# A change to a kernel

A Trainium2 kernel in raw Bass. Each change is traced through the code before it is run; then its result is given, and at the end why.

## The inputs

The reference program's inputs, by name, type and shape:

~~~text
x: float32 [4, 1024, 512]
cond_1024: float32 [4, 512]
mask_BxS_bf1: bool [4, 1024]
L0_cond_torus_dist: float32 [1, 1024, 1024]
L0_cond_ln1_g: float32 [512]
L0_cond_ln1_b: float32 [512]
L0_cond_Wqkv: float32 [512, 1536]
L0_cond_Wout: float32 [512, 512]
L0_cond_torus_scale: float32 [16]
L0_cond_ln2_g: float32 [512]
L0_cond_ln2_b: float32 [512]
L0_cond_W1: float32 [512, 2048]
L0_cond_b1: float32 [2048]
L0_cond_W2: float32 [2048, 512]
L0_cond_b2: float32 [512]
L0_cond_Wt: float32 [512, 1024]
L0_cond_bt: float32 [1024]
L1_cond_g1: float32 [512]
L1_cond_w_ada1: float32 [1024, 512]
L1_cond_b_ada1: float32 [1024]
L1_cond_w_qkv: float32 [1536, 512]
L1_cond_b_qkv: float32 [1536]
L1_cond_w_proj: float32 [512, 512]
L1_cond_b_proj: float32 [512]
L1_cond_g2: float32 [512]
L1_cond_w_ada2: float32 [1024, 512]
L1_cond_b_ada2: float32 [1024]
L1_cond_w_fc1: float32 [2048, 512]
L1_cond_b_fc1: float32 [2048]
L1_cond_w_fc2: float32 [512, 2048]
L1_cond_b_fc2: float32 [512]
~~~

## The kernel

This version passes the check below. Parts that the changes do not touch are left out, as marked.

~~~python
from contextlib import ExitStack
import concourse.bass as bass
from concourse import mybir
F32, F32R, BF16, U8 = mybir.dt.float32, mybir.dt.float32r, mybir.dt.bfloat16, mybir.dt.uint8
ACT, ALU, AX = mybir.ActivationFunctionType, mybir.AluOpType, mybir.AxisListType
P = 128
B, L, D, H, F = 4, 1024, 512, 16, 2048
HD = D // H
T = B * L
DC, FC, LT = D // P, F // P, L // P
BLK = 512
NBLK, TPB = T // BLK, BLK // P
NT = T // P
INV_SQRT_HD = float(HD) ** -0.5
LN_EPS, RMS_EPS, Q_EPS = 1e-5, 1e-6, 1e-5
ROUND = 12582912.0
# ... lines 17 to 20 left out
    def up(self, by=1):
        self.n += by
        return self.h, by
class Engine:
    def __init__(self, e, own):
        self.e, self.own, self.seen = e, own, {}
    def wait_ge(self, sem, value):
        value += sem.base
        if value > self.seen.get(sem, 0):
            self.e.wait_ge(sem.h, value)
            self.seen[sem] = value
    def settle(self):
        self.wait_ge(self.own, self.own.n - self.own.base)
class Ring:
    def __init__(self, bufs):
        self.bufs, self.n, self.freed, self.at = bufs, 0, [()] * len(bufs), {}
    def take(self, eng, key, *freed):
        k = self.n % len(self.bufs)
        self.n += 1
        for sem, value in self.freed[k]:
            eng.wait_ge(sem, value)
        self.freed[k] = freed
        self.at[key] = self.bufs[k]
        return self.bufs[k]
class Loads:
    def __init__(self, bufs, sems):
        self.bufs, self.sems, self.n, self.freed, self.at = bufs, sems, 0, [()] * len(bufs), {}
    def take(self, eng, key, n_dma, *freed):
        k = self.n % len(self.bufs)
        self.n += 1
        for sem, value in self.freed[k]:
            eng.wait_ge(sem, value)
        self.freed[k] = freed
        self.at[key] = self.bufs[k], self.sems[k], self.sems[k].n - self.sems[k].base + 16 * n_dma
        return self.bufs[k], self.sems[k]
    def ready(self, eng, key):
        buf, sem, value = self.at[key]
        eng.wait_ge(sem, value)
        return buf
# ... lines 60 to 62 left out
    def room(self, eng, i):
        k, before = i % len(self.bufs), i // len(self.bufs)
        eng.wait_ge(self.sems[k], 16 * self.n_dma * before)
        return self.bufs[k]
    def of(self, i):
        k = i % len(self.bufs)
        return self.bufs[k], self.sems[k]
    def done(self, eng):
        for sem in self.sems:
            eng.wait_ge(sem, sem.n - sem.base)
# ... lines 73 to 77 left out
        self.sp = Engine(nc.sync, self.new_sem())
# ... lines 79 to 83 left out
        self.K, self.nc, self.name, self.sems, self.n = K, K.nc, name, [], 0
# ... lines 85 to 92 left out
    def sem(self):
        s = self.K.spare.pop(0) if self.K.spare else self.K.new_sem()
        s.base = s.n
        self.sems.append(s)
        return s
    def sb(self, name, shape, dt=F32):
        return self.ctx.enter_context(self.nc.sbuf_tensor(f"{name}", shape, dt))
    def ps(self, name, shape, dt=F32):
        return self.ctx.enter_context(self.nc.psum_tensor(f"{name}", shape, dt))
    def ring(self, name, n, shape, dt=F32):
        return Ring([self.sb(f"{name}{i}", shape, dt) for i in range(n)])
    def ps_ring(self, name, n, shape, dt=F32):
        return Ring([self.ps(f"{name}{i}", shape, dt) for i in range(n)])
    def loads(self, name, n, shape, dt=F32):
        return Loads([self.sb(f"{name}{i}", shape, dt) for i in range(n)], [self.sem() for _ in range(n)])
    def stores(self, name, n, shape, dt=F32, n_dma=1):
        return Stores([self.sb(f"{name}{i}", shape, dt) for i in range(n)], [self.sem() for _ in range(n)], n_dma)
# ... lines 110 to 113 left out
    nc, a, pe, dve, act, pool, sp = K.nc, K.a, K.pe, K.dve, K.act, K.pool, K.sp
# ... lines 115 to 119 left out
        hi = [S.sb(f"hThi{i}", [P, DC, BLK], F32R) for i in range(2)]
        lo = [S.sb(f"hTlo{i}", [P, DC, BLK], F32R) for i in range(2)]
# ... lines 122 to 124 left out
        qst = S.stores("qstage", 4, [P, 2, BLK], F32R, 2)
        vst = S.stores("vstage", 2, [P, D])
        ps_r = S.ps_ring("pA", 7, [P, BLK])
# ... lines 128 to 133 left out
        s_var, s_pow, s_x, s_turned, s_hT, s_hi, s_lo = (S.sem() for _ in range(7))
        s_mm, s_qhi, s_qlo, s_v = (S.sem() for _ in range(4))
        x_rows = a["x"].rearrange("b l d -> (b l) d")
        N_CONST = 7
        def load_x(i):
            x, s = xs.take(sp, i, 1, (s_turned, DC * (i + 1)))
            nc.sync.dma_start(x[:], x_rows[i * BLK:(i + 1) * BLK, :].rearrange("(t p) d -> p t d", p=P)).then_inc(*s.up(16))
# ... lines 141 to 169 left out
        def turn(i):
            x = xs.at[i][0]
            pe.wait_ge(s_x, i + 1)
            for c in range(DC):
                ps = ps_r.take(pe, ("turned", i, c), (s_hT, DC * i + c + 1))
                for t in range(TPB):
                    op = nc.tensor.transpose(ps[:, t * P:(t + 1) * P], x[:, t, c * P:(c + 1) * P], K.ident[:])
                op.then_inc(*s_turned.up())
# ... lines 178 to 266 left out
        def low_half(i):
            dve.wait_ge(s_hi, i + 1)
            if i >= 2:
                dve.wait_ge(s_mm, (2 * DC + TPB) * (i - 1))
            nc.vector.tensor_tensor(lo[i % 2][:], hT[:], hi[i % 2][:], ALU.subtract).then_inc(*s_lo.up())
# ... lines 272 to 323 left out
PAIR, GRP = 2, 4
QW = L // 4
HALF = LT // 2
# ... lines 327 to 330 left out
    nc, a, pe, dve, act, pool, sp = K.nc, K.a, K.pe, K.dve, K.act, K.pool, K.sp
    bias = lay == 0
# ... lines 333 to 341 left out
        pT = [S.sb(f"PT{n_}{i}", [P, LT, L]) for i in range(2)]
# ... lines 343 to 347 left out
        pt_r = S.ps_ring(f"pt{n_}", 3, [P, HALF, P])
# ... lines 349 to 430 left out
        def turn(s):
            sn = sn_b[s % 5]
            pe.wait_ge(s_exp, s + 1)
            for g in range(2):
                ps = pt_r.take(pe, ("turn", s, g), copied(s, g))
                for i in range(HALF):
                    op = nc.tensor.transpose(ps[:, i, :], sn[:, (g * HALF + i) * P:(g * HALF + i + 1) * P], K.ident[:])
                op.then_inc(*s_turn.up())
# ... lines 439 to 541 left out
def rstd_start(K, v, var, scale, eps, s_var):
    K.nc.vector.tensor_scalar(v, var, scale, eps, ALU.mult, ALU.add).then_inc(*s_var.up())
def rstd_pow(K, r, v, s_pow):
    K.nc.gpsimd.tensor_tensor(r, v, K.mhalf[:, 0:1], ALU.pow).then_inc(*s_pow.up())
def rstd_end(K, v, r, t):
    nc, dve = K.nc, K.dve
    nc.vector.tensor_scalar(t, r, r, v, ALU.mult, ALU.mult).then_inc(*dve.own.up())
    dve.settle()
    nc.vector.tensor_scalar(t, t, -0.5, 1.5, ALU.mult, ALU.add).then_inc(*dve.own.up())
    dve.settle()
    nc.vector.tensor_tensor(r, r, t, ALU.mult).then_inc(*dve.own.up())
    dve.settle()
SRC = {"qkv": "w_qkvT", "proj": "w_projT", "fc1": "w_fc1T", "fc2": "w_fc2T", "ada1": "w_ada1T", "ada2": "w_ada2T"}
SHAPE = {"qkv": (D, 3 * D), "proj": (D, D), "fc1": (D, F), "fc2": (F, D), "ada1": (D, 2 * D), "ada2": (D, 2 * D)}
# ... lines 556 to 558 left out
    rows, cols = SHAPE[n]
# ... lines 560 to 565 left out
    nc, a, pe, dve, act, pool, sp = K.nc, K.a, K.pe, K.dve, K.act, K.pool, K.sp
    outer = ExitStack()
    with outer:
        sb = lambda name, shape, dt=F32: outer.enter_context(nc.sbuf_tensor(name, shape, dt))
# ... lines 570 to 574 left out
def stage_outproj(K, w1h, w1l, w2h, w2l, raw_b):
    nc, a, pe, dve, act, pool, sp = K.nc, K.a, K.pe, K.dve, K.act, K.pool, K.sp
    with Stage(K, "C") as S:
# ... lines 578 to 580 left out
        o_l, x_l = S.loads("oC", 3, [P, D]), S.loads("xC", 4, [P, D])
# ... lines 582 to 585 left out
        st = [S.sb(f"statC{i}", [P, 12]) for i in range(4)]
        hT = [S.sb(f"hTC{i}", [P, DC, P]) for i in range(2)]
        hi, lo = S.stores("hChi", 3, [P, DC, P], F32R), S.stores("hClo", 3, [P, DC, P], F32R)
# ... lines 589 to 591 left out
        s_To, s_oh, s_ol, s_mm, s_x, s_var, s_pow, s_xh, s_Tx, s_hT, s_hi, s_lo, s_xb = (S.sem() for _ in range(13))
# ... lines 593 to 597 left out
        def load_w(j):
            src, _, _, kc, n = pieces_w[j]
            buf, s = raw.take(sp, j, 1, (s_wlo, j + 1))
            nc.sync.dma_start(buf[:].rearrange("p (c n) -> p c n", n=n), src.rearrange("(c p) n -> p c n", p=P)).then_inc(*s.up(16))
        def split_hi(j):
            _, hi_w, _, _, n = pieces_w[j]
            buf = raw.ready(act, j)
            nc.scalar.activation(hi_w, buf[:].rearrange("p (c n) -> p c n", n=n), ACT.Copy).then_inc(*s_whi.up())
        def split_lo(j):
            _, hi_w, lo_w, _, n = pieces_w[j]
            dve.wait_ge(s_whi, j + 1)
            nc.vector.tensor_tensor(lo_w, raw.at[j][0][:].rearrange("p (c n) -> p c n", n=n), hi_w, ALU.subtract).then_inc(*s_wlo.up())
        def load_tile(i):
            rows = slice(i * P, (i + 1) * P)
# ... lines 612 to 615 left out
        def sync_program():
# ... lines 617 to 622 left out
            for s in range(NT + 4):
# ... lines 624 to 632 left out
                if 0 <= s - 4 < NT:
                    i = s - 4
                    rows = slice(i * P, (i + 1) * P)
# ... lines 636 to 641 left out
        def tensor_program():
            for s in range(NT + 4):
                if s < NT:
                    ps, o = po_r.take(pe, s, (s_ol, s + 1)), o_l.ready(pe, s)
# ... lines 646 to 648 left out
                if 0 <= s - 1 < NT:
                    i = s - 1
                    ps = pm_r.take(pe, i, (s_x, i + 1))
# ... lines 652 to 657 left out
                if 0 <= s - 3 < NT:
                    i = s - 3
                    ps = px_r.take(pe, i, (s_hT, i + 1))
# ... lines 661 to 664 left out
        def scalar_program():
            split_hi(0)
            split_hi(1)
            for s in range(NT + 4):
# ... lines 669 to 675 left out
                if 0 <= s - 3 < NT:
# ... lines 677 to 681 left out
                    for c in range(DC):
                        op = nc.scalar.activation(hT[i % 2][:, c, :], px_r.at[i][:, c * P:(c + 1) * P], ACT.Identity,
                                                  bias=b2[:, c:c + 1], scale=g2[:, c:c + 1])
                    op.then_inc(*s_hT.up())
        def vector_program():
# ... lines 687 to 721 left out
        def gpsimd_program():
# ... lines 723 to 740 left out
def stage_fc0(K, w1h, w1l, w2h, w2l, raw_b):
    nc, a, pe, dve, act, pool, sp = K.nc, K.a, K.pe, K.dve, K.act, K.pool, K.sp
    LAG = 2
    with Stage(K, "M") as S:
# ... lines 745 to 752 left out
        x_l = S.loads("xM", 4, [P, D])
# ... lines 754 to 764 left out
        s_asum, s_tot, s_totr, s_tern, s_raw, s_cn, s_cT, s_cq, s_ada, s_emb, s_embr = (S.sem() for _ in range(11))
# ... lines 766 to 772 left out
        at = {}
        n_raw = n_tern = 0
        for kind, i, n, c, piece in work:
# ... lines 776 to 782 left out
        def load_h2(i):
            cols = slice(i * BLK, (i + 1) * BLK)
# ... lines 785 to 787 left out
        def sync_work(kind, i, n, c, piece):
# ... lines 789 to 799 left out
            rows, cols, wide = piece
# ... lines 801 to 805 left out
        def sync_store(kind, i, n, c, piece):
            if kind != "tern" or n.startswith("ada"):
                return
            rows, cols, wide = piece
# ... lines 810 to 814 left out
        def sync_program():
# ... lines 816 to 821 left out
            for u in range(N_STEP):
# ... lines 823 to 832 left out
                if f == 4:
                    for t in range(TPB):
                        rows = slice(i * BLK + t * P, i * BLK + (t + 1) * P)
# ... lines 836 to 844 left out
        def store_x2(i):
            for t in range(TPB):
                rows = slice(i * BLK + t * P, i * BLK + (t + 1) * P)
# ... lines 848 to 853 left out
        def fc1(u):
            i, f = divmod(u, FC)
            h, l = hi_l.ready(pe, i), lo_l.ready(pe, i)
            ps = pf_r.take(pe, u, (s_gf, u + 1))
# ... lines 858 to 903 left out
        def scalar_program():
            act.wait_ge(s_b1, 16)
            for u in range(N_STEP):
# ... lines 907 to 914 left out
                nc.scalar.activation(gh[u % 3][:], gf[u % 2][:], ACT.Copy).then_inc(*s_gh.up())
        def vector_work(kind, i, n, c, piece):
            q = [m for _, m in TERN_ORDER].index(n)
            if kind == "sum":
                buf = raw.ready(dve, (kind, n, c))
                if c == 0 and q:
                    dve.wait_ge(s_tot, q)
                nc.vector.tensor_reduce(asum[:, c:c + 1], buf[:], AX.X, ALU.add, apply_absolute_value=True).then_inc(*s_asum.up())
                dve.wait_ge(s_asum, s_asum.n - s_asum.base)
                nc.vector.engine_nop().then_inc(*s_raw.up())
            elif kind == "mean":
                rows, cols = SHAPE[n]
                w = K.wmean[:, i:i + 1]
                dve.wait_ge(s_tot, q + 1)
                nc.vector.tensor_reduce(w, misc[:, 0:len(pieces(n))], AX.X, ALU.add).then_inc(*s_totr.up())
                dve.wait_ge(s_totr, q + 1)
                nc.vector.tensor_scalar(w, w, 1.0 / (rows * cols), Q_EPS, ALU.mult, ALU.max).then_inc(*dve.own.up())
                dve.settle()
                nc.vector.reciprocal(wsc[:], w).then_inc(*dve.own.up())
                dve.settle()
            elif kind == "tern":
                buf, k = raw.ready(dve, (kind, n, c)), at["store", n, c]
                nc.vector.tensor_scalar(buf[:], buf[:], wsc[:], ROUND, ALU.mult, ALU.add).then_inc(*dve.own.up())
                dve.settle()
                nc.vector.tensor_scalar(buf[:], buf[:], ROUND, 1.0, ALU.subtract, ALU.min).then_inc(*dve.own.up())
                dve.settle()
# ... lines 941 to 946 left out
                nc.vector.tensor_scalar(tern.of(k)[0][:], buf[:], -1.0, None, ALU.max).then_inc(*s_tern.up())
                dve.wait_ge(s_tern, k + 1)
                nc.vector.engine_nop().then_inc(*s_raw.up())
            else:
# ... lines 951 to 953 left out
                for r in half_rows:
                    nc.vector.tensor_scalar(ct2[r, j:j + 1], cm2[r, :], K.wmean[r, i:i + 1], 1.0 / 127.0, ALU.mult, ALU.mult).then_inc(*dve.own.up())
                dve.settle()
                for half, r in enumerate(half_rows):
                    nc.vector.scalar_tensor_tensor(cn2[r, :], misc[r, :], ct2[r, j:j + 1], cn2[r, :],
                                                   ALU.mult, ALU.add).then_inc(*s_embr.up())
                    dve.wait_ge(s_embr, 2 * j + half + 1)
                    nc.vector.tensor_scalar(cn2[r, :], cn2[r, :], 1.0 if half == 0 else 0.0, None, ALU.add).then_inc(*s_emb.up())
        tern_of = {k: (n, c) for (kind, n, c), k in at.items() if kind == "store"}
# ... lines 963 to 966 left out
            dve.wait_ge(sem, 16 * before)
        def vector_program():
            dve.wait_ge(s_cond, 32)
            for r in half_rows:
                nc.vector.tensor_reduce(cm2[r, :], cn2[r, :], AX.X, ALU.max, apply_absolute_value=True).then_inc(*dve.own.up())
            dve.settle()
            for r in half_rows:
                nc.vector.tensor_scalar(cm2[r, :], cm2[r, :], Q_EPS, None, ALU.max).then_inc(*dve.own.up())
            dve.settle()
            nc.vector.reciprocal(cs[:], cm).then_inc(*dve.own.up())
            dve.settle()
            nc.vector.tensor_scalar(cs[:], cs[:], 127.0, None, ALU.mult).then_inc(*dve.own.up())
            dve.settle()
            nc.vector.tensor_scalar(cn, cn, cs[:, 0:1], ROUND, ALU.mult, ALU.add).then_inc(*dve.own.up())
            dve.settle()
            nc.vector.tensor_scalar(cn, cn, ROUND, 127.0, ALU.subtract, ALU.min).then_inc(*s_cn.up())
            dve.wait_ge(s_cT, 1)
            nc.vector.tensor_copy(cqT[:], misc[:, 0:DC * B].rearrange("p (c b) -> p c b", b=B)).then_inc(*s_cq.up())
            for u in range(N_STEP + LAG):
                if u < N_STEP:
                    dve.wait_ge(s_gh, u + 1)
                    if u >= 3:
                        dve.wait_ge(s_f2, TPB * (u - 2))
                    nc.vector.tensor_tensor(gl[u % 3][:], gf[u % 2][:], gh[u % 3][:], ALU.subtract).then_inc(*s_gl.up())
                i, f = divmod(u - LAG, FC)
                if u >= LAG and f == FC - 1:
                    for t in range(TPB):
                        x = x_l.ready(dve, (i, t))
                        dve.wait_ge(s_f2, TPB * (u - LAG) + t + 1)
                        nc.vector.tensor_tensor(x[:], pacc[t][:], x[:], ALU.add).then_inc(*s_x2.up())
                    dve.wait_ge(s_bpb, 16)
                    for t in range(TPB):
                        k = TPB * i + t
                        dve.wait_ge(s_x2, k + 1)
                        if k:
                            dve.wait_ge(s_xbst, 16 * k)
                        nc.vector.tensor_tensor(xb2[:], x_l.at[i, t][0][:], bpb[:], ALU.add).then_inc(*s_xb.up())
                if u < len(work):
                    vector_work(*work[u])
        sync_program()
# ... lines 1007 to 1012 stand in the diff
    nc.sync.dma_start(gg[:], K.a[f"L1_cond_g{i}"].partition_broadcast(P)).then_inc(*s_g.up(16))
    def load(b):
        nc.sync.dma_start(G[:, b, :], K.emb_s[i][b, 0, :].partition_broadcast(P)).then_inc(*s_b[b].up(16))
        nc.sync.dma_start(Sh[:, b, :], K.emb_s[i][b, 1, :].partition_broadcast(P)).then_inc(*s_b[b].up(16))
    def ready(b, s_G):
        K.pool.wait_ge(s_g, 16)
        K.pool.wait_ge(s_b[b], 32)
        nc.gpsimd.tensor_tensor(G[:, b, :], G[:, b, :], gg[:], ALU.mult).then_inc(*s_G.up())
    return G, Sh, load, ready
def step_of(K, src, step, sc, s_step):
    nc, dve = K.nc, K.dve
    nc.vector.tensor_reduce(step, src, AX.X, ALU.max, apply_absolute_value=True).then_inc(*dve.own.up())
    dve.settle()
    nc.vector.tensor_scalar(step, step, Q_EPS, 1.0 / 127.0, ALU.max, ALU.mult).then_inc(*dve.own.up())
    dve.settle()
    nc.vector.reciprocal(sc, step).then_inc(*s_step.up())
# ... lines 1029 to 1227 stand in the diff
    with Stage(K, "F") as S:
        wp, w1, w2 = S.sb("wtproj", [P, DC, D], BF16), S.sb("wtfc1", [P, DC, F], BF16), S.sb("wtfc2", [P, FC, D], BF16)
        brow, braw, blow = S.sb("browF", [3, F], F32R), S.sb("brawF", [3, F]), S.sb("blowF", [3, F], F32R)
        bf2, winv = S.sb("bf2", [P, D]), S.sb("winv", [P, 1])
        o_l, x_l = S.loads("oF", 3, [P, D]), S.loads("xF", 4, [P, D])
        x3 = [S.sb(f"x3F{i}", [P, D]) for i in range(4)]
        xo = S.stores("xoF", 8, [P, D])
        jo, jx = [S.sb(f"joF{i}", [P, D]) for i in range(2)], [S.sb(f"jxF{i}", [P, D]) for i in range(2)]
        junk = S.sb("sqF", [P, D])
        xn = [S.sb(f"xnF{i}", [P, D]) for i in range(3)]
        oq, xq = [S.sb(f"oqF{i}", [P, D], BF16) for i in range(2)], [S.sb(f"xqF{i}", [P, D], BF16) for i in range(2)]
        oT, xT = [S.sb(f"oTF{i}", [P, DC, P], BF16) for i in range(2)], [S.sb(f"xTF{i}", [P, DC, P], BF16) for i in range(2)]
        rc, rT = [S.sb(f"rcF{i}", [P, 3], F32R) for i in range(2)], [S.sb(f"rTF{i}", [3, P], F32R) for i in range(2)]
        sm = [S.sb(f"smF{i}", [P, 16]) for i in range(12)]
        h = [S.sb(f"hF{i}", [P, F]) for i in range(3)]
        hq = [S.sb(f"hqF{i}", [P, F], BF16) for i in range(2)]
        hT = [S.sb(f"hTF{i}", [P, FC, P], BF16) for i in range(2)]
        pw = [S.ps(f"pwF{i}", [P, 2 * D]) for i in range(2)]
        px, ph = S.ps("pxF", [P, 2 * D], BF16), S.ps("phF", [P, 2 * D], BF16)
        pp, p2 = S.ps("ppF", [P, D]), S.ps("p2F", [P, D])
        s_wp, s_w1, s_b1, s_w2, s_g, s_brow, s_blow, s_row, s_bf2 = (S.sem() for _ in range(9))
        s_ada = [S.sem() for _ in range(B)]
        s_so, s_jo, s_oq, s_To, s_oT, s_pp, s_x3, s_sq, s_rs, s_xb, s_G = (S.sem() for _ in range(11))
        s_xg, s_sx, s_jx, s_rc, s_xq, s_Tx, s_xT, s_f1, s_ga, s_gb = (S.sem() for _ in range(10))
        s_sh, s_jh, s_hq, s_Th, s_hT, s_f2, s_y = (S.sem() for _ in range(7))
        out_rows = K.out.rearrange("b l d -> (b l) d")
        TAIL = 7
        def col(i, c):
            return sm[i % 12][:, c:c + 1]
        def load_tile(i):
            rows = slice(i * P, (i + 1) * P)
            o, s = o_l.take(sp, i, 1, (s_jo, i + 1))
            nc.sync.dma_start(o[:], K.o_s[rows, :]).then_inc(*s.up(16))
            x, s = x_l.take(sp, i, 1, (s_x3, i + 1))
            nc.sync.dma_start(x[:], K.x2b_s[rows, :]).then_inc(*s.up(16))
        load_tile(0)
        nc.sync.dma_start(wp[:], K.tern_s["proj"].rearrange("(c p) n -> p c n", p=P)).then_inc(*s_wp.up(16))
        G, Sh, load_b, ready_b = load_ada(K, S, 2, s_g, s_ada)
        def sync_program():
            load_b(0)
            load_tile(1)
            nc.sync.dma_start(braw[:], a["L1_cond_b_fc1"].partition_broadcast(3)).then_inc(*s_b1.up(16))
            nc.sync.dma_start(w1[:], K.tern_s["fc1"].rearrange("(c p) n -> p c n", p=P)).then_inc(*s_w1.up(16))
            load_tile(2)
            nc.sync.dma_start(bf2[:], a["L1_cond_b_fc2"].partition_broadcast(P)).then_inc(*s_bf2.up(16))
            sp.wait_ge(s_blow, 1)
            nc.sync.dma_start(brow[1:2, :].bitcast(F32), blow[1:2, :].bitcast(F32)).then_inc(*s_row.up(16))
# ... lines 1275 to 1277 left out
            for s in range(NT + TAIL):
                if s + 3 < NT:
                    load_tile(s + 3)
                if 0 <= s - 6 < NT:
                    i = s - 6
                    buf, sem = xo.of(i)
                    sp.wait_ge(s_y, i + 1)
                    nc.sync.dma_start(out_rows[i * P:(i + 1) * P, :], buf[:]).then_inc(*sem.up(16))
            xo.done(sp)
        def turn_o(i):
# ... lines 1288 to 1290 left out
            if i >= 2:
                pe.wait_ge(s_xT, i - 1)
            for c in range(DC):
                op = nc.tensor.transpose(px[:, c * P:(c + 1) * P], oq[i % 2][:, c * P:(c + 1) * P], K.identb[:])
            op.then_inc(*s_To.up())
        def project(i):
            pe.wait_ge(s_wp, 16)
            pe.wait_ge(s_oT, i + 1)
            if i >= 1:
                pe.wait_ge(s_x3, i)
            for d in range(DC):
                op = nc.tensor.matmul(pp[:], oT[i % 2][:, d, :], wp[:, d, :], start=d == 0, stop=d == DC - 1)
            op.then_inc(*s_pp.up())
        def turn_x(i):
            pe.wait_ge(s_xq, i + 1)
            pe.wait_ge(s_rc, i + 1)
            pe.wait_ge(s_oT, min(i + 2, NT))
            if i >= 1:
                pe.wait_ge(s_xT, i)
            for c in range(DC):
                nc.tensor.transpose(px[:, c * P:(c + 1) * P], xq[i % 2][:, c * P:(c + 1) * P], K.identb[:])
            nc.tensor.transpose(px[0:3, D:D + 2 * P].bitcast(F32), rc[i % 2][:].bitcast(F32), K.ident[:]).then_inc(*s_Tx.up())
        def fc1(i, n):
            pe.wait_ge(s_w1, 16)
            pe.wait_ge(s_row, 16)
            pe.wait_ge(s_xT, i + 1)
            if i >= 1:
                pe.wait_ge((s_ga, s_gb)[n], i)
            for g in range(2):
                cols = slice((2 * n + g) * D, (2 * n + g + 1) * D)
                for d in range(DC):
                    nc.tensor.matmul(pw[n][:, g * D:(g + 1) * D], xT[i % 2][:, d, :], w1[:, d, cols], start=d == 0, stop=False)
# ... lines 1323 to 1369 left out
        def square(i):
            act.wait_ge(s_x3, i + 1)
            act.wait_ge(s_sq, i)
            nc.scalar.activation(junk[:], x3[i % 4][:], ACT.Square, accum_out=col(i, 3)).then_inc(*s_sq.up())
        def round_x(i):
            act.wait_ge(s_sx, i + 1)
            if i >= 2:
                act.wait_ge(s_xq, i - 1)
            nc.scalar.activation(jx[i % 2][:], xn[i % 3][:], ACT.Identity, scale=col(i, 8), bias=K.round[:]).then_inc(*s_jx.up())
        def copy_xT(i):
            act.wait_ge(s_Tx, i + 1)
            if i >= 2:
                act.wait_ge(s_f1, 2 * (i - 1))
            nc.scalar.activation(rT[i % 2][:], px[0:3, D:D + 2 * P].bitcast(F32), ACT.Copy)
            nc.scalar.activation(xT[i % 2][:], px[:, 0:D].rearrange("p (c q) -> p c q", q=P), ACT.Copy).then_inc(*s_xT.up())
# ... lines 1385 to 1420 left out
        def largest(src, dst):
            nc.vector.tensor_reduce(dst, src, AX.X, ALU.max, apply_absolute_value=True).then_inc(*dve.own.up())
        def step(i, c):
            dve.settle()
            nc.vector.tensor_scalar(col(i, c), col(i, c), Q_EPS, 1.0 / 127.0, ALU.max, ALU.mult).then_inc(*dve.own.up())
            dve.settle()
            return nc.vector.reciprocal(col(i, c + 1), col(i, c))
        def scale(i, dst, src, m):
# ... lines 1429 to 1434 left out
        def quantise(dst, src):
            return nc.vector.tensor_scalar(dst[:], src[:], ROUND, 127.0, ALU.subtract, ALU.min)
# ... lines 1437 to 1444 left out
        def times_g(i):
            b = i * P // L
            dve.wait_ge(s_G, b + 1)
            dve.wait_ge(s_x3, i + 1)
            if i >= 3:
                dve.wait_ge(s_jx, i - 2)
            nc.vector.tensor_tensor(xn[i % 3][:], x3[i % 4][:], G[:, b, :], ALU.mult).then_inc(*s_xg.up())
        def normalise(i):
            dve.wait_ge(s_rs, i + 1)
            dve.wait_ge(s_xg, i + 1)
            nc.vector.scalar_tensor_tensor(xn[i % 3][:], xn[i % 3][:], col(i, 5), Sh[:, i * P // L, :], ALU.mult, ALU.add).then_inc(*dve.own.up())
# ... lines 1456 to 1476 left out
        def vector_program():
# ... lines 1478 to 1526 left out
        def inverse_root(i):
# ... lines 1528 to 1538 left out
        def gpsimd_program():
            for i in range(NT):
                if i % LT == 0:
                    ready_b(i // LT, s_G)
                inverse_root(i)
                pool.wait_ge(s_bf2, 16)
                pool.wait_ge(s_x3, i + 1)
                buf = xo.room(pool, i)
                nc.gpsimd.tensor_tensor(buf[:], x3[i % 4][:], bf2[:], ALU.add).then_inc(*s_xb.up())
# ... lines 1548 to 1555 left out
        K = Kernel(nc, top, a, out)
        def scratch(name, shape, dt=F32):
            return nc.dram_tensor(name, shape, dt, kind="Internal").ap()
        K.qk_s = {(w, p): scratch(f"s_{w}{p}", (D, T)) for w in "qk" for p in ("hi", "lo")}
        K.v_s, K.o_s = scratch("s_v", (T, D)), scratch("s_o", (T, D))
        K.x1_s, K.x2_s, K.x2b_s = (scratch("s_" + n, (T, D)) for n in ("x1", "x2", "x2b"))
        K.h2_s = {p: scratch(f"s_h2{p}", (D, T)) for p in ("hi", "lo")}
        K.tern_s = {n: scratch("s_t" + n, SHAPE[n], BF16) for n in ("qkv", "proj", "fc1", "fc2")}
        K.emb_s = {i: scratch(f"s_emb{i}", (B, 2, D)) for i in (1, 2)}
        sb = lambda name, shape, dt=F32: top.enter_context(nc.sbuf_tensor(name, shape, dt))
        K.ident, K.identb, K.ones = sb("ident", [P, P]), sb("identb", [P, P], BF16), sb("ones", [P, P])
        K.G0, K.B0, K.ascale = sb("G0", [P, DC, B]), sb("B0", [P, DC, B]), sb("ascale", [P, H])
        K.cpad, K.mhalf = sb("cpad", [B, L], F32R), sb("mhalf", [P, TPB])
        K.round, K.wmean = sb("round", [P, 1]), sb("wmean", [P, 6])
# ... lines 1570 to 1596 left out
~~~

## The check

Each version is built for the chip and then run in the instruction-level simulator with its race detector on. The run must end, and the outputs must be finite and agree with the reference within bounds. A version can fail by a data race, a semaphore race, a deadlock, NaN or inf, wrong values, a read of memory that it has not written, or a refusal by the build. The simulator fills memory that was never written with NaN and refuses most reads of bytes that still belong to an earlier tile.

## Change 1, to the kernel above

~~~diff
--- before.py
+++ after.py
@@ -1007,6 +1007,39 @@
         tensor_program()
         scalar_program()
         vector_program()
+PIECES = ((0, 0), (0, 1), (0, 2), (1, 0), (1, 1), (2, 0))
+def bias_rows(K, S, name, n, s_raw, s_split, s_row):
+    nc, dve, sp = K.nc, K.dve, K.sp
+    rows, rest = S.sb("brow" + name, [6, n], BF16), S.sb("brest" + name, [6, n])
+    second, third = S.sb("bp2" + name, [6, n], BF16), S.sb("bp3" + name, [6, n], BF16)
+    def load(src):
+        nc.sync.dma_start(rest[:], src.partition_broadcast(6)).then_inc(*s_raw.up(16))
+    def split():
+        dve.wait_ge(s_raw, 16)
+        nc.vector.tensor_copy(rows[:], rest[:]).then_inc(*dve.own.up())
+        dve.settle()
+        nc.vector.tensor_tensor(rest[:], rest[:], rows[:], ALU.subtract).then_inc(*dve.own.up())
+        dve.settle()
+        nc.vector.tensor_copy(second[:], rest[:]).then_inc(*dve.own.up())
+        dve.settle()
+        nc.vector.tensor_tensor(third[:], rest[:], second[:], ALU.subtract).then_inc(*s_split.up())
+    def place():
+        sp.wait_ge(s_split, 1)
+        for row, (_, piece) in enumerate(PIECES):
+            if piece:
+                nc.sync.dma_start(rows[row:row + 1, :], (None, second, third)[piece][row:row + 1, :]).then_inc(*s_row.up(16))
+    return rows, load, split, place
+def inverse_pieces(K, rc, left, sc, winv, s_rc):
+    nc, pool = K.nc, K.pool
+    nc.gpsimd.tensor_scalar(left, sc, winv, 1.0, ALU.mult, ALU.mult).then_inc(*pool.own.up())
+    pool.settle()
+    nc.gpsimd.tensor_copy(rc[:, 0:3], left.to_broadcast([P, 3])).then_inc(*pool.own.up())
+    pool.settle()
+    nc.gpsimd.tensor_tensor(left, left, rc[:, 0:1], ALU.subtract).then_inc(*pool.own.up())
+    pool.settle()
+    nc.gpsimd.tensor_copy(rc[:, 3:5], left.to_broadcast([P, 2])).then_inc(*pool.own.up())
+    pool.settle()
+    nc.gpsimd.tensor_tensor(rc[:, 5:6], left, rc[:, 3:4], ALU.subtract).then_inc(*s_rc.up())
 def load_ada(K, S, i, s_g, s_b):
     nc, sp = K.nc, K.sp
     G, Sh, gg = S.sb(f"Gada{i}", [P, B, D]), S.sb(f"Sada{i}", [P, B, D]), S.sb(f"gada{i}", [P, D])
@@ -1029,199 +1062,223 @@
 def stage_qkv1(K):
     nc, a, pe, dve, act, pool, sp = K.nc, K.a, K.pe, K.dve, K.act, K.pool, K.sp
     with Stage(K, "D") as S:
-        wq = S.sb("wtqkv", [P, DC, 3 * D], BF16)
-        bT, bqT, bvb = S.sb("bqkT", [P, 2 * DC]), S.sb("bqT", [P, DC]), S.sb("bvb", [P, D])
-        x_l = S.loads("xD", 6, [P, D])
-        xn, jk = [S.sb(f"xnD{i}", [P, D]) for i in range(4)], [S.sb(f"jkD{i}", [P, D]) for i in range(3)]
+        wq, winv = S.sb("wtqkv", [P, DC, 3 * D], BF16), S.sb("winvD", [P, 1])
+        x_l = S.loads("xD", 8, [P, D])
+        xn, jx = [S.sb(f"xnD{i}", [P, D]) for i in range(4)], [S.sb(f"jxD{i}", [P, D]) for i in range(2)]
         junk = S.sb("sqD", [P, D])
-        xq = [S.sb(f"xqD{i}", [P, D], BF16) for i in range(3)]
-        sm = [S.sb(f"smD{i}", [P, 8]) for i in range(8)]
-        dg = [S.sb(f"dgD{i}", [P, P]) for i in range(3)]
-        xT = [S.sb(f"xTD{i}", [P, DC, BLK], BF16) for i in range(3)]
-        tb = [S.sb(f"TbD{i}", [P, 2, BLK]) for i in range(2)]
-        dq = [S.sb(f"dqD{i}", [P, TPB]) for i in range(3)]
-        tm = [S.sb(f"tmD{i}", [P, BLK]) for i in range(3)]
-        qst, vst = S.stores("qstageD", 4, [P, 2, BLK], F32R, 2), S.stores("vstageD", 2, [P, D])
-        ps_r, pt_r, pb = S.ps_ring("pD", 4, [P, BLK]), S.ps_ring("ptD", 2, [P, DC * P], BF16), [S.ps(f"pbD{i}", [P, BLK]) for i in range(2)]
-        s_w, s_b, s_g, s_sq, s_var, s_pow, s_xn, s_xm, s_step, s_jk, s_xq, s_dq, s_dg = (S.sem() for _ in range(13))
-        s_T, s_xT, s_bc, s_tb, s_mm, s_tm, s_qhi, s_qlo, s_v, s_G, s_bq = (S.sem() for _ in range(11))
+        xq = [S.sb(f"xqD{i}", [P, D], BF16) for i in range(2)]
+        xT = [S.sb(f"xTD{i}", [P, DC, P], BF16) for i in range(2)]
+        rc, rT = [S.sb(f"rcD{i}", [P, 6], BF16) for i in range(2)], [S.sb(f"rTD{i}", [6, P], BF16) for i in range(2)]
+        sm = [S.sb(f"smD{i}", [P, 16]) for i in range(16)]
+        row = {w: [S.sb(f"{w}rowD{i}", [P, D]) for i in range(2)] for w in "qk"}
+        st = {w: S.stores(w + "stD", 2, [P, 2, DC, BLK], F32R, 2) for w in "qk"}
+        vst = S.stores("vstD", 4, [P, D])
+        px = S.ps("pxD", [P, 2 * D], BF16)
+        pr, pT = {w: S.ps(f"p{w}D", [P, D]) for w in "qkv"}, {w: S.ps(f"pT{w}D", [P, DC, P]) for w in "qk"}
+        s_w, s_g, s_braw, s_split, s_row, s_winv, s_G = (S.sem() for _ in range(7))
         s_ada = [S.sem() for _ in range(B)]
-        N_GRP = 2 * DC + TPB
-        TAIL = 9
+        s_sq, s_rs, s_xg, s_xn, s_sx, s_jx, s_dq, s_rc, s_xq, s_Tx, s_xT, s_v = (S.sem() for _ in range(12))
+        s_m, s_e, s_T, s_hi, s_lo = ({w: S.sem() for w in "qkv"} for _ in range(5))
+        TAIL = 8
+        factor = {"q": -INV_SQRT_HD, "k": 1.0}
+        brow, load_bias, split_bias, place_bias = bias_rows(K, S, "D", 3 * D, s_braw, s_split, s_row)
+        def col(i, c):
+            return sm[i % 16][:, c:c + 1]
         def load_x(i):
-            x, s = x_l.take(sp, i, 1, (s_xn, i + 1))
+            x, s = x_l.take(sp, i, 1, (s_xg, i + 1), (s_sq, i + 1))
             nc.sync.dma_start(x[:], K.x2_s[i * P:(i + 1) * P, :]).then_inc(*s.up(16))
-        nc.sync.dma_start(bT[:], a["L1_cond_b_qkv_cols"][:, 0:2 * DC]).then_inc(*s_b.up(16))
-        nc.sync.dma_start(bvb[:], a["L1_cond_b_qkv"][2 * D:3 * D].partition_broadcast(P)).then_inc(*s_b.up(16))
+        load_x(0)
         G, Sh, load_b, ready_b = load_ada(K, S, 1, s_g, s_ada)
-        def groups(s):
-            i, q = divmod(s - 7, TPB)
-            return [(i, j) for j in range(3 * q, 3 * q + 3)] if 0 <= i < NBLK else []
         def sync_program():
-            load_x(0)
             load_b(0)
+            load_bias(a["L1_cond_b_qkv"])
             for i in range(1, 4):
                 load_x(i)
             nc.sync.dma_start(wq[:], K.tern_s["qkv"].rearrange("(c p) n -> p c n", p=P)).then_inc(*s_w.up(16))
+            place_bias()
             for b in range(1, B):
                 load_b(b)
             for s in range(NT + TAIL):
                 if s + 4 < NT:
                     load_x(s + 4)
-                for i, j in groups(s - 1):
-                    if j < 2 * DC:
-                        w, c = "qk"[j // DC], j % DC
-                        buf, sem = qst.of(2 * DC * i + j)
-                        sp.wait_ge(s_qlo, 2 * DC * i + j + 1)
-                        for n, part in enumerate(("hi", "lo")):
-                            nc.sync.dma_start(K.qk_s[w, part][c * P:(c + 1) * P, i * BLK:(i + 1) * BLK],
-                                              buf[:, n, :].bitcast(F32)).then_inc(*sem.up(16))
-                    else:
-                        t = j - 2 * DC
-                        buf, sem = vst.of(TPB * i + t)
-                        sp.wait_ge(s_v, TPB * i + t + 1)
-                        nc.sync.dma_start(K.v_s[i * BLK + t * P:i * BLK + (t + 1) * P, :], buf[:]).then_inc(*sem.up(16))
-            qst.done(sp)
-            vst.done(sp)
-        def turn(i):
-            blk, t = divmod(i, TPB)
-            ps = pt_r.take(pe, i, (s_xT, i + 1))
+                i = s - 4
+                if 0 <= i < NT:
+                    buf, sem = vst.of(i)
+                    sp.wait_ge(s_v, i + 1)
+                    nc.sync.dma_start(K.v_s[i * P:(i + 1) * P, :], buf[:]).then_inc(*sem.up(16))
+                    if i % TPB == TPB - 1:
+                        cols = slice(i // TPB * BLK, (i // TPB + 1) * BLK)
+                        for w in "qk":
+                            buf, sem = st[w].of(i // TPB)
+                            sp.wait_ge(s_lo[w], i + 1)
+                            for n, part in enumerate(("hi", "lo")):
+                                nc.sync.dma_start(K.qk_s[w, part][:, cols].rearrange("(c p) t -> p c t", p=P),
+                                                  buf[:, n].bitcast(F32)).then_inc(*sem.up(16))
+            for r in (vst, st["q"], st["k"]):
+                r.done(sp)
+        def turn_x(i):
             pe.wait_ge(s_xq, i + 1)
+            pe.wait_ge(s_rc, i + 1)
+            if i >= 1:
+                pe.wait_ge(s_xT, i)
             for c in range(DC):
-                op = nc.tensor.transpose(ps[:, c * P:(c + 1) * P], xq[i % 3][:, c * P:(c + 1) * P], K.identb[:])
-            op.then_inc(*s_T.up())
-            pe.wait_ge(s_dg, i + 1)
-            if t == 0 and blk >= 2:
-                pe.wait_ge(s_tb, 2 * (blk - 1))
-            nc.tensor.matmul(pb[blk % 2][:, t * P:(t + 1) * P], K.ones[:], dg[i % 3][:], start=True, stop=True).then_inc(*s_bc.up())
+                nc.tensor.transpose(px[:, c * P:(c + 1) * P], xq[i % 2][:, c * P:(c + 1) * P], K.identb[:])
+            nc.tensor.transpose(px[0:6, D:D + P], rc[i % 2][:], K.identb[:]).then_inc(*s_Tx.up())
+        def project(i, w):
+            pe.wait_ge(s_xT, i + 1)
+            if i >= 1:
+                pe.wait_ge(s_v if w == "v" else s_e[w], i)
+            cols = slice("qkv".index(w) * D, ("qkv".index(w) + 1) * D)
+            for d in range(DC):
+                nc.tensor.matmul(pr[w][:], xT[i % 2][:, d, :], wq[:, d, cols], start=d == 0, stop=False)
+            nc.tensor.matmul(pr[w][:], rT[i % 2][:], brow[:, cols], start=False, stop=True).then_inc(*s_m[w].up())
+        def turn_row(i, w):
+            pe.wait_ge(s_e[w], i + 1)
+            if i >= 1:
+                pe.wait_ge(s_lo[w], i)
+            for c in range(DC):
+                op = nc.tensor.transpose(pT[w][:, c, :], row[w][i % 2][:, c * P:(c + 1) * P], K.ident[:])
+            op.then_inc(*s_T[w].up())
         def tensor_program():
             pe.wait_ge(s_w, 16)
+            pe.wait_ge(s_row, 48)
             for s in range(NT + TAIL):
-                for i, j in groups(s):
-                    x = xT[i % 3]
-                    pe.wait_ge(s_xT, TPB * (i + 1))
-                    if j < 2 * DC:
-                        ps = ps_r.take(pe, (i, j), (s_tm, 2 * DC * i + j + 1))
-                        for d in range(DC):
-                            op = nc.tensor.matmul(ps[:], wq[:, d, j * P:(j + 1) * P], x[:, d, :], start=d == 0, stop=d == DC - 1)
-                    else:
-                        t = j - 2 * DC
-                        ps = ps_r.take(pe, (i, j), (s_v, TPB * i + t + 1))
-                        for d in range(DC):
-                            op = nc.tensor.matmul(ps[:], x[:, d, t * P:(t + 1) * P], wq[:, d, 2 * D:3 * D], start=d == 0, stop=d == DC - 1)
-                    op.then_inc(*s_mm.up())
-                if 0 <= s - 3 < NT:
-                    turn(s - 3)
+                if 0 <= s - 1 < NT:
+                    project(s - 1, "k")
+                    project(s - 1, "v")
+                if s < NT:
+                    turn_x(s)
+                if 0 <= s - 1 < NT:
+                    turn_row(s - 1, "q")
+                    turn_row(s - 1, "k")
+                if s < NT:
+                    project(s, "q")
+        def square(i):
+            x = x_l.ready(act, i)
+            if i >= 16:
+                act.wait_ge(s_v, i - 15)
+            act.wait_ge(s_sq, i)
+            nc.scalar.activation(junk[:], x[:], ACT.Square, accum_out=col(i, 3)).then_inc(*s_sq.up())
+        def round_x(i):
+            act.wait_ge(s_sx, i + 1)
+            if i >= 2:
+                act.wait_ge(s_xq, i - 1)
+            nc.scalar.activation(jx[i % 2][:], xn[i % 4][:], ACT.Identity, scale=col(i, 8), bias=K.round[:]).then_inc(*s_jx.up())
+        def copy_xT(i):
+            act.wait_ge(s_Tx, i + 1)
+            if i >= 2:
+                act.wait_ge(s_m["v"], i - 1)
+            nc.scalar.activation(rT[i % 2][:], px[0:6, D:D + P], ACT.Copy)
+            nc.scalar.activation(xT[i % 2][:], px[:, 0:D].rearrange("p (c q) -> p c q", q=P), ACT.Copy).then_inc(*s_xT.up())
+        def scale_row(i, w):
+            act.wait_ge(s_dq, i + 1)
+            act.wait_ge(s_m[w], i + 1)
+            if i >= 2:
+                act.wait_ge(s_T[w], i - 1)
+            nc.scalar.activation(row[w][i % 2][:], pr[w][:], ACT.Copy, scale=col(i, 9)).then_inc(*s_e[w].up())
+        def high_half(i, w):
+            buf, t = st[w].room(act, i // TPB), i % TPB
+            act.wait_ge(s_T[w], i + 1)
+            nc.scalar.activation(buf[:, 0, :, t * P:(t + 1) * P], pT[w][:], ACT.Copy, scale=factor[w]).then_inc(*s_hi[w].up())
         def scalar_program():
             for s in range(NT + TAIL):
+                if 0 <= s - 5 < NT:
+                    copy_xT(s - 5)
+                if 0 <= s - 6 < NT:
+                    high_half(s - 6, "q")
+                if 0 <= s - 4 < NT:
+                    round_x(s - 4)
+                if 0 <= s - 6 < NT:
+                    high_half(s - 6, "k")
                 if s < NT:
-                    x = x_l.ready(act, s)
-                    if s >= 8:
-                        act.wait_ge(s_dq, s - 7)
-                    act.wait_ge(s_sq, s)
-                    nc.scalar.activation(junk[:], x[:], ACT.Square, accum_out=sm[s % 8][:, 0:1]).then_inc(*s_sq.up())
+                    square(s)
+                if 0 <= s - 5 < NT:
+                    scale_row(s - 5, "q")
+                    scale_row(s - 5, "k")
+        def times_g(i):
+            b = i * P // L
+            x = x_l.ready(dve, i)
+            dve.wait_ge(s_G, b + 1)
+            if i >= 4:
+                dve.wait_ge(s_jx, i - 3)
+            nc.vector.tensor_tensor(xn[i % 4][:], x[:], G[:, b, :], ALU.mult).then_inc(*s_xg.up())
+        def normalise(i):
+            dve.wait_ge(s_rs, i + 1)
+            dve.wait_ge(s_xg, i + 1)
+            nc.vector.scalar_tensor_tensor(xn[i % 4][:], xn[i % 4][:], col(i, 5), Sh[:, i * P // L, :], ALU.mult, ALU.add).then_inc(*s_xn.up())
+        def quantise(i):
+            dve.wait_ge(s_jx, i + 1)
+            if i >= 2:
+                dve.wait_ge(s_Tx, i - 1)
+            nc.vector.tensor_scalar(xq[i % 2][:], jx[i % 2][:], ROUND, 127.0, ALU.subtract, ALU.min).then_inc(*s_xq.up())
+        def low_half(i, w):
+            buf, t = st[w].of(i // TPB)[0], i % TPB
+            dve.wait_ge(s_hi[w], i + 1)
+            nc.vector.scalar_tensor_tensor(buf[:, 1, :, t * P:(t + 1) * P], pT[w][:], factor[w], buf[:, 0, :, t * P:(t + 1) * P],
+                                           ALU.mult, ALU.subtract).then_inc(*s_lo[w].up())
+        def largest(i):
+            dve.wait_ge(s_xn, i + 1)
+            nc.vector.tensor_reduce(col(i, 7), xn[i % 4][:], AX.X, ALU.max, apply_absolute_value=True).then_inc(*dve.own.up())
+        def scale_v(i):
+            buf = vst.room(dve, i)
+            dve.wait_ge(s_dq, i + 1)
+            dve.wait_ge(s_m["v"], i + 1)
+            nc.vector.tensor_scalar(buf[:], pr["v"][:], col(i, 9), 1.0, ALU.mult, ALU.mult).then_inc(*s_v.up())
+        def step(i):
+            dve.settle()
+            nc.vector.tensor_scalar(col(i, 7), col(i, 7), Q_EPS, 1.0 / 127.0, ALU.max, ALU.mult).then_inc(*dve.own.up())
+            dve.settle()
+            nc.vector.reciprocal(col(i, 8), col(i, 7)).then_inc(*s_sx.up())
+        def vector_program():
+            nc.vector.reciprocal(winv[:], K.wmean[:, 0:1]).then_inc(*s_winv.up())
+            for s in range(NT + TAIL):
+                if s < NT:
+                    times_g(s)
+                if 0 <= s - 1 < NT:
+                    normalise(s - 1)
+                if 0 <= s - 2 < NT:
+                    quantise(s - 2)
+                if 0 <= s - 4 < NT:
+                    low_half(s - 4, "q")
+                    low_half(s - 4, "k")
+                if 0 <= s - 1 < NT:
+                    largest(s - 1)
+                if 0 <= s - 3 < NT:
+                    scale_v(s - 3)
+                if 0 <= s - 1 < NT:
+                    step(s - 1)
+                if s == 0:
+                    split_bias()
+        def inverse_root(i):
+            v, r, t = col(i, 4), col(i, 5), col(i, 6)
+            pool.wait_ge(s_sq, i + 1)
+            nc.gpsimd.tensor_scalar(v, col(i, 3), 1.0 / D, RMS_EPS, ALU.mult, ALU.add).then_inc(*pool.own.up())
+            pool.settle()
+            nc.gpsimd.tensor_tensor(r, v, K.mhalf[:, 0:1], ALU.pow).then_inc(*pool.own.up())
+            pool.settle()
+            nc.gpsimd.tensor_scalar(t, r, r, v, ALU.mult, ALU.mult).then_inc(*pool.own.up())
+            pool.settle()
+            nc.gpsimd.tensor_scalar(t, t, -0.5, 1.5, ALU.mult, ALU.add).then_inc(*pool.own.up())
+            pool.settle()
+            nc.gpsimd.tensor_tensor(r, r, t, ALU.mult).then_inc(*s_rs.up())
+        def gpsimd_program():
+            pool.wait_ge(s_winv, 1)
+            for s in range(NT + TAIL):
                 if 0 <= s - 2 < NT:
                     i = s - 2
-                    act.wait_ge(s_step, i + 1)
-                    if i >= 3:
-                        act.wait_ge(s_xq, i - 2)
-                    nc.scalar.activation(jk[i % 3][:], xn[i % 4][:], ACT.Identity, scale=sm[i % 8][:, 5:6], bias=K.round[:]).then_inc(*s_jk.up())
-                for i, j in groups(s):
-                    if j >= 2 * DC:
-                        continue
-                    if j == 0:
-                        act.wait_ge(s_bc, TPB * (i + 1))
-                        if i >= 2:
-                            act.wait_ge(s_tm, 2 * DC * (i - 1))
-                        nc.scalar.activation(tb[i % 2][:, 0, :], pb[i % 2][:], ACT.Copy, scale=-INV_SQRT_HD).then_inc(*s_tb.up())
-                        nc.scalar.activation(tb[i % 2][:, 1, :], pb[i % 2][:], ACT.Copy).then_inc(*s_tb.up())
-                    u = 2 * DC * i + j
-                    act.wait_ge(s_bq, 1)
-                    sg = qst.room(act, u)
-                    act.wait_ge(s_tm, u + 1)
-                    bcol = bqT[:, j:j + 1] if j < DC else bT[:, j:j + 1]
-                    nc.scalar.activation(sg[:, 0, :], tm[u % 3][:], ACT.Identity, bias=bcol).then_inc(*s_qhi.up())
-                if 0 <= s - 3 < NT:
-                    i = s - 3
-                    blk, t = divmod(i, TPB)
-                    act.wait_ge(s_T, i + 1)
-                    if blk >= 3:
-                        act.wait_ge(s_mm, N_GRP * (blk - 2))
-                    nc.scalar.activation(xT[blk % 3][:, :, t * P:(t + 1) * P], pt_r.at[i][:].rearrange("p (c q) -> p c q", q=P),
-                                         ACT.Copy).then_inc(*s_xT.up())
-        def vector_program():
-            dve.wait_ge(s_b, 32)
-            nc.vector.tensor_scalar(bqT[:], bT[:, 0:DC], -INV_SQRT_HD, None, ALU.mult).then_inc(*s_bq.up())
-            for s in range(NT + TAIL):
+                    pool.wait_ge(s_sx, i + 1)
+                    nc.gpsimd.tensor_scalar(col(i, 9), col(i, 7), K.wmean[:, 0:1], 1.0, ALU.mult, ALU.mult).then_inc(*s_dq.up())
+                    if i >= 2:
+                        pool.wait_ge(s_Tx, i - 1)
+                    inverse_pieces(K, rc[i % 2], col(i, 10), col(i, 8), winv[:], s_rc)
                 if s < NT:
-                    dve.wait_ge(s_sq, s + 1)
-                    rstd_start(K, sm[s % 8][:, 1:2], sm[s % 8][:, 0:1], 1.0 / D, RMS_EPS, s_var)
-                if 0 <= s - 1 < NT:
-                    i = s - 1
-                    b, t = i * P // L, sm[i % 8]
-                    dve.wait_ge(s_pow, i + 1)
-                    rstd_end(K, t[:, 1:2], t[:, 2:3], t[:, 3:4])
-                    dve.wait_ge(s_G, b + 1)
-                    if i >= 4:
-                        dve.wait_ge(s_jk, i - 3)
-                    nc.vector.scalar_tensor_tensor(xn[i % 4][:], x_l.at[i][0][:], t[:, 2:3], G[:, b, :], ALU.mult, ALU.mult).then_inc(*s_xn.up())
-                if 0 <= s - 2 < NT:
-                    i = s - 2
-                    dve.wait_ge(s_xm, i + 1)
-                    step_of(K, xn[i % 4][:], sm[i % 8][:, 4:5], sm[i % 8][:, 5:6], s_step)
-                for i, j in groups(s):
-                    if j < 2 * DC:
-                        u = 2 * DC * i + j
-                        dve.wait_ge(s_tb, 2 * i + 1 + j // DC)
-                        dve.wait_ge(s_mm, N_GRP * i + j + 1)
-                        if u >= 3:
-                            dve.wait_ge(s_qlo, u - 2)
-                        nc.vector.tensor_tensor(tm[u % 3][:], ps_r.at[i, j][:], tb[i % 2][:, j // DC, :], ALU.mult).then_inc(*s_tm.up())
-                    else:
-                        t = j - 2 * DC
-                        buf = vst.room(dve, TPB * i + t)
-                        dve.wait_ge(s_mm, N_GRP * i + j + 1)
-                        nc.vector.scalar_tensor_tensor(buf[:], ps_r.at[i, j][:], dq[i % 3][:, t:t + 1], bvb[:], ALU.mult, ALU.add).then_inc(*s_v.up())
-                for i, j in groups(s):
-                    if j < 2 * DC:
-                        u = 2 * DC * i + j
-                        sg = qst.of(u)[0]
-                        bcol = bqT[:, j:j + 1] if j < DC else bT[:, j:j + 1]
-                        dve.wait_ge(s_qhi, u + 1)
-                        nc.vector.scalar_tensor_tensor(sg[:, 1, :], tm[u % 3][:], bcol, sg[:, 0, :], ALU.add, ALU.subtract).then_inc(*s_qlo.up())
-                if 0 <= s - 3 < NT:
-                    i = s - 3
-                    blk, t = divmod(i, TPB)
-                    dve.wait_ge(s_jk, i + 1)
-                    if i >= 3:
-                        dve.wait_ge(s_T, i - 2)
-                    nc.vector.tensor_scalar(xq[i % 3][:], jk[i % 3][:], ROUND, 127.0, ALU.subtract, ALU.min).then_inc(*s_xq.up())
-                    if t == 0 and blk >= 3:
-                        dve.wait_ge(s_v, TPB * (blk - 2))
-                    nc.vector.tensor_scalar(dq[blk % 3][:, t:t + 1], sm[i % 8][:, 4:5], K.wmean[:, 0:1], 1.0, ALU.mult, ALU.mult).then_inc(*s_dq.up())
-        def gpsimd_program():
-            for s in range(NT + TAIL):
-                if s < NT and s % LT == 0:
-                    ready_b(s // LT, s_G)
-                if s < NT:
-                    pool.wait_ge(s_var, s + 1)
-                    rstd_pow(K, sm[s % 8][:, 2:3], sm[s % 8][:, 1:2], s_pow)
-                if 0 <= s - 1 < NT:
-                    i = s - 1
-                    b = i * P // L
-                    pool.wait_ge(s_xn, i + 1)
-                    nc.gpsimd.tensor_tensor(xn[i % 4][:], xn[i % 4][:], Sh[:, b, :], ALU.add).then_inc(*s_xm.up())
-                if 0 <= s - 3 < NT:
-                    i = s - 3
-                    blk, t = divmod(i, TPB)
-                    pool.wait_ge(s_dq, i + 1)
-                    if i >= 3:
-                        pool.wait_ge(s_bc, i - 2)
-                    nc.gpsimd.tensor_scalar(dg[i % 3][:], K.ident[:], dq[blk % 3][:, t:t + 1], 1.0, ALU.mult, ALU.mult).then_inc(*s_dg.up())
+                    if s % LT == 0:
+                        ready_b(s // LT, s_G)
+                    inverse_root(s)
         sync_program()
         tensor_program()
+        vector_program()
         scalar_program()
-        vector_program()
         gpsimd_program()
 def stage_mlp1(K):
     nc, a, pe, dve, act, pool, sp = K.nc, K.a, K.pe, K.dve, K.act, K.pool, K.sp
~~~

### Trace

1. Hunks in order.
 - Hunk 1 adds `PIECES`, `bias_rows` (`rows`, `rest`, `second`, `third`, six partitions, semaphores `s_raw`, `s_split`, `s_row`) and `inverse_pieces` (GpSimd, `rc` columns 0 to 5).
 - Hunk 2 rewrites `stage_qkv1`: new SBUF tiles, a fixed PSUM set (`px`, `pr`, `pT`) and 54 semaphores.
 - Q and k now come out row-major, are scaled in `row`, are transposed to `pT`, and are split into `st` hi and lo.
 - Bias enters through a six-row matmul. GpSimd computes the inverse root. `vector_program()` is traced before `scalar_program()`.

2. Space.
 - PSUM: `px` [P,1024] BF16 is 2 KiB, `pr` is three tiles of 2 KiB, and `pT` is two tiles of 4*128*4 = 2 KiB. That makes six banks of eight.
 - SBUF per partition, in KiB: wq 12, x 16, xn 8, jx 4, junk 2, xq 2, xT 2, rT 0.5, sm 1, row 8, st 4*16 = 64, vst 8, bias 3+6+3+3 = 15, ada 8+8+2 = 18. The sum is about 161.5, and the printed constants add a few more. That is well below 208.
 - Semaphores: 16 for buffers, 7, 4, 12 and 15, so 54. The printed lines of stage F use 56, so the kernel already takes that many.

3. Bias rows.
 - `rows` = bf16(b) in all six rows. `rest` becomes b minus that, `second` = bf16(rest), `third` = rest minus second, with a `dve.settle()` between each pair.
 - `place` overwrites rows 1, 2, 4 with pieces 1, 2, 1, which is three DMAs and 48. `pe.wait_ge(s_row, 48)` needs all of them, so a shared semaphore cannot pass early.
 - Can a DMA overwrite `rows` while VectorE still reads it? That read settles before `second` is made, and `s_split` comes later. Closed.
 - `rc` holds pieces h,h,h,m,m,l. Against rows 0,1,2,0,1,0 this matches `PIECES`.

4. Values.
 - `left` = `col 8` * `winv` = 1/(step*wmean), and `col 9` = step*wmean. The evacuation by `col 9` gives product*dq + b.
 - Dropped cross terms are about 2^-24 relative.
 - The factor for q, `-INV_SQRT_HD`, now covers product and bias, as `bqT` and `tb` did. `low_half` computes pT*factor minus hi, with the same factor as `high_half`.

5. Operand legality.
 - Transposes keep dtype: bf16 `rc` to bf16 `px[0:6, D:D+P]`, and F32 `row` to F32 `pT`.
 - The transpose of `rc` has 128 output columns, an even count from byte 1024, so each pair fills an aligned word under the rule the Trainium skill gives for 2-byte transposes.
 - GpSimd touches only `sm`, `rc`, `G`, `gg`, `winv`, `wmean`, all SBUF. VectorE takes one PSUM input at most. The matmul with K = 6 has both operands at partition 0.
 - `ACT.Copy` with a [P,1] scale is an AP scale on a plain copy; the Trainium skill says the instruction takes a per-partition scale.

6. Could `start` in one group disturb another? Each `pr[w]` has its own bank, and the bf16 bias matmul has `start=False, stop=True` in the same bank. The transposes in `px` do not accumulate. Closed.

7. PSUM reuse.
 - `px`: `turn_x(i)` waits `s_xT >= i`. The `rT` copy carries no increment, yet it precedes the `xT` copy on ScalarE, which is strict FIFO per the Trainium skill's page "TensorE: Matmul & The Clock Gate".
 - `pr`: `project(i, w)` waits `s_e[w] >= i` or `s_v >= i`.
 - `pT`: PE waits `s_lo[w] >= i`. VectorE reads only after `s_hi[w] >= i+1`, so the ScalarE and VectorE reads of one bank never overlap, and `s_lo` implies the ScalarE read is over.

8. SBUF slots.
 - `xT`/`rT` slot i%2: `s_m["v"] >= i-1`. PE issues q(i-2), then k, then v, so v is the last reader.
 - `rc`: `s_Tx >= i-1`. The increment sits on the `rc` transpose itself, and the xq transposes precede it.
 - `row`: `s_T[w] >= i-1`. `jx`: `s_xq >= i-1`.
 - `xn` (4): `times_g(4)` waits `s_jx >= 1`. `largest(0)` is earlier on VectorE and settled in `step`.
 - `x` (8): `load_x(8)` waits `s_xg >= 1` and `s_sq >= 1`, both readers.

9. Statistics, 16 slots. `square(16)` waits `s_v >= 1`. Is `col(0,9)` still read by `scale_row(0)`? That is ScalarE step 5, before step 16 on the same queue. GpSimd rewrites column 9 of tile 16 only after `s_sx` of 16, which follows `s_rs`, which follows `s_sq` of 16. Closed. Column 10 is GpSimd's alone, and column 8's readers feed `s_jx` and `s_rc`, both ahead of v.

10. Stores.
 - `room(act, i // TPB)` with n_dma 2: tile 8 is block 2, slot 0, and waits 32. Sync gives 32 at s=7, after `s_lo[w] >= 4`. VectorE writes the lo half after `s_hi`, hence after the same wait.
 - `vst` slot for tile 4 waits 16, which is given at sync step 4.
 - The last block goes out at s = 35, within 40 trips.

11. Start-up. Sync stops at `place_bias` for `s_split`. VectorE step 0 needs x 0 (loaded) and `s_G >= 1`. GpSimd needs `s_winv` (VectorE's first instruction), gg and `load_b(0)`, all issued before. Then `split_bias` needs `s_braw`, loaded before. No cycle.

12. Steady state, tile i.
 - `quantise(i)` is VectorE step i+2 and needs `round_x(i)` in ScalarE step i+4. That step first runs `copy_xT(i-1)` and `high_half(i-2,"q")`.
 - `copy_xT(i-1)` needs `turn_x(i-1)`. That needs xq(i-1), VectorE step i+1; rc(i-1), GpSimd step i+1, fed by `step(i-1)` in VectorE step i; and PE's earlier v(i-2), which needs `s_v` of i-3, VectorE step i.
 - `high_half(i-2)` needs `turn_row(i-2)`. That needs `s_e` from ScalarE step i+3 and `s_lo` of i-3 from VectorE step i+1.
 - All come earlier than VectorE step i+2, so the suspected loop does not close.

13. The rest of VectorE step d.
 - `low_half(d-4,"k")` needs ScalarE step d+2 past `round_x(d-2)`, fed by VectorE step d-1.
 - `scale_v(d-3)` needs v(d-3), so xT(d-3), the head of ScalarE step d+2. `k(d-3)` before it needs `s_e` of d-4, ScalarE step d+1.
 - At d=8, `times_g(8)` needs `ready_b(1)` in GpSimd step 8, behind the pieces of tile 6. These want `s_Tx >= 5`, so xq(4) (VectorE step 6) and `s_xT` of 3 (ScalarE step 8, fed only by `turn_x(3)`). Free.
 - Last tile 31: ScalarE reaches `high_half` at s=37 and VectorE `low_half` at s=35, both below 40.

14. Weighing. The riskiest new access is `pT`, shared by PE, ScalarE and VectorE in one bank; it is closed by `dve.wait_ge(s_hi[w], i + 1)` and `pe.wait_ge(s_lo[w], i)`. Next is the offset schedule of step 12, which counts out free of a cycle. What remains is a builder refusal of `to_broadcast` or the AP scale on Copy, for which no printed line speaks. The forecast is a pass.

Verdict before the run: it passes the check (chance of passing: 85 in 100).

### Result

The version passed the check. It also gave the right result on a Trainium2 chip.

## Why change 1 passed

A near version failed with a data race:

~~~text
RaceCondition: Single-core race (core 0)
WRITE(xD0) without proper synchronization with prior op READ(xD0) which is Activation instruction #1783, but this WRITE is only synchronized with Activation instructions through #1782. The current op is SDMA packets on HWDGE queue of SP (qSPDynamicHW) engines 0,1,2,3,4,5,6,7,8,9,10,11,12,13,14,15 (#905 on engine 0).
Prior Instruction I-29056 : ACT Activation wait:S[s33]>=118 out=[dt.float32@sqD_set:[[512, 128], [1, 512]], dt.float32@smD0_set+3:[[16, 128], [1, 1]]] in=[dt.float32@xD0_set:[[512, 128], [1, 512]], 0, 1, 0] func=ActivationFunctionType.Square  update:S[s33]++1
[cut]
~~~

From that version to this one:

~~~diff
--- before.py
+++ after.py
@@ -1086,5 +1086,5 @@
             return sm[i % 16][:, c:c + 1]
         def load_x(i):
-            x, s = x_l.take(sp, i, 1, (s_xg, i + 1))
+            x, s = x_l.take(sp, i, 1, (s_xg, i + 1), (s_sq, i + 1))
             nc.sync.dma_start(x[:], K.x2_s[i * P:(i + 1) * P, :]).then_inc(*s.up(16))
         load_x(0)
~~~

The easiest place to break is the reuse of `x_l` slots. In `stage_qkv1` each `x` tile now has two independent readers: `times_g` on VectorE, which signals `s_xg`, and `square` on ScalarE, which signals `s_sq`. In the removed code the only free condition was `(s_xn, i + 1)`. It was enough because the `s_xn` instruction came after `s_pow`, which came after `s_var`, which VectorE raised only after `dve.wait_ge(s_sq, s + 1)`.

The new `times_g` multiplies by `G` before any root is known and never waits for `s_sq`. So for tile 0, `s_xg` says nothing about `square` of the same tile. The line `x_l.take(sp, i, 1, (s_xg, i + 1), (s_sq, i + 1))` restores that order: with eight buffers, `load_x(8)` waits for both semaphores to reach 1 above their bases.

The near version lacks only `(s_sq, i + 1)`. Its message names that pair: a SP-queue DMA writes `xD0` while the earlier `Square` activation that reads `xD0` is unordered, the write being synchronised only through the Activation instruction before it. The rule comes from the code and the message: a refill must wait on every compute reader that the other waits do not imply.

The trace in hindsight. The forecast was right. Step 8 decided it, with "`load_x(8)` waits `s_xg >= 1` and `s_sq >= 1`, both readers", although step 14 ranked `pT` as the riskiest access instead. Step 2 is false in "The sum is about 161.5": its own parts add to 160.5 KiB. Step 5 is false in "GpSimd touches only `sm`, `rc`, `G`, `gg`, `winv`, `wmean`": `inverse_root` also reads `K.mhalf`, in SBUF. Step 13 is false in "fed only by `turn_x(3)`": `copy_xT(3)` also waits `s_m["v"] >= 2`. None changes the verdict. The run settles the doubt of step 14 about `to_broadcast` and the AP scale on `ACT.Copy`: the build took both, and the chip gave the right result.

To carry over. When a change splits one consumer of a loaded buffer into work that no longer waits for a second reader on another engine, check that the refill waits on both readers' semaphores. List every reader of the slot and ask which of them the remaining wait really implies.
